# A change to a kernel

A Trainium2 kernel in raw Bass. Each change is traced through the code before it is run; then its result is given, and at the end why.

## The inputs

From the reference program:

~~~python
kernel_name = 'mk_dlrm_tower_d1_rec_r8_48d76f'
~~~

The reference program's inputs, by name, type and shape:

~~~text
dense_ctx: float32 [1024, 16]
ids: int32 [1024, 40]
tbl_0: float32 [1250, 64]
tbl_1: float32 [1250, 64]
tbl_2: float32 [1250, 64]
tbl_3: float32 [1000, 64]
tbl_4: float32 [125000, 64]
tbl_5: float32 [125000, 64]
tbl_6: float32 [1250, 64]
tbl_7: float32 [125000, 64]
tbl_8: float32 [1250, 64]
tbl_9: float32 [12500, 64]
tbl_10: float32 [12500, 64]
tbl_11: float32 [1250, 64]
tbl_12: float32 [12500, 64]
tbl_13: float32 [1000, 64]
tbl_14: float32 [12500, 64]
tbl_15: float32 [12500, 64]
tbl_16: float32 [12500, 64]
tbl_17: float32 [1000, 64]
tbl_18: float32 [12500, 64]
tbl_19: float32 [1000, 64]
tbl_20: float32 [1250, 64]
tbl_21: float32 [1000, 64]
tbl_22: float32 [1250, 64]
tbl_23: float32 [1250, 64]
tbl_24: float32 [1250, 64]
tbl_25: float32 [1250, 64]
tbl_26: float32 [1250, 64]
tbl_27: float32 [1000, 64]
tbl_28: float32 [1250, 64]
tbl_29: float32 [1250, 64]
tbl_30: float32 [1000, 64]
tbl_31: float32 [1250, 64]
tbl_32: float32 [1250, 64]
tbl_33: float32 [1250, 64]
tbl_34: float32 [1000, 64]
tbl_35: float32 [1250, 64]
tbl_36: float32 [1250, 64]
tbl_37: float32 [1000, 64]
tbl_38: float32 [1000, 64]
tbl_39: float32 [1000, 64]
W_top1: float32 [796, 512]
b_top1: float32 [512]
W_top2: float32 [512, 256]
b_top2: float32 [256]
W_top3: float32 [256, 1]
L0_rec_kernel: float32 [64, 780, 64]
~~~

## The kernel

This version passes the check below.

~~~python
from contextlib import ExitStack
import numpy as np
import concourse.bass as bass
from concourse import mybir
P = 128
FIELDS, EMBED, BATCH = 40, 64, 1024
DENSE, HID1, HID2 = 16, 512, 256
BLOCKS = FIELDS // 2
HALF = 512
HALVES = BATCH // HALF
BTILES = BATCH // P
QUAD = 4
GROUP = 16 * QUAD
CHUNK = 4
STEP_COLS = 2 * P
RAW_RING, X_RING, Y_RING = 4, 2, 8
R_RING, HL_RING = 3, 2
def pair_index(i, j):
    return i * (2 * FIELDS - i - 1) // 2 + (j - i - 1)
def plan():
    steps, tiles = [], []
    for n in range(BLOCKS):
        if n % 2:
            steps.append(("diag", n, n, len(tiles)))
            tiles.append([(2 * n - 2, 2 * n - 1), (2 * n, 2 * n + 1)])
        for m in range(n):
            steps.append(("full", n, m, len(tiles)))
            tiles.append([(2 * m, 2 * n), (2 * m + 1, 2 * n)])
            tiles.append([(2 * m, 2 * n + 1), (2 * m + 1, 2 * n + 1)])
    return steps, tiles
STEPS, TILES = plan()
NSTEPS, NTILES = len(STEPS), len(TILES)
CHUNKS = NSTEPS // CHUNK
QUADS = -(-NTILES // QUAD)
GROUPS = -(-NTILES // GROUP)
DENSE_ROW = P - DENSE
SEL = 32 - 2
assert NSTEPS % CHUNK == 0
def z_row(q):
    return q // GROUP, 32 * (q % QUAD) + 2 * ((q % GROUP) // QUAD)
def turn_steps():
    first = [next((s for s, x in enumerate(STEPS) if x[1] == n), 0) for n in range(BLOCKS)]
    out = [0, 0]
    for n in range(2, BLOCKS):
        ahead = 0 if n <= 6 else 2
        out.append(first[n] - ahead)
    return out
TURN = turn_steps()
def build(nc, dense_t, ids, tables, w1, b1, w2, b2, w3, kstream, consts, out):
    F32, F32R, I32 = mybir.dt.float32, mybir.dt.float32r, mybir.dt.int32
    ALU, ACT = mybir.AluOpType, mybir.ActivationFunctionType
    with ExitStack() as ctx:
        def sb(name, shape, dt=F32):
            return ctx.enter_context(nc.sbuf_tensor(name, shape, dt))
        def sem(name):
            return ctx.enter_context(nc.semaphore(name))
        cst = sb("cst", [P, P + SEL + 32])
        ident = cst[:, 0:P]
        sel = cst[:, P:P + SEL + 32]
        idx = sb("idx", [P, BTILES, FIELDS], I32)
        raw = sb("raw", [P, RAW_RING, BTILES, P])
        emb = sb("emb", [P, BLOCKS, BATCH])
        diag_emb = sb("diag_emb", [P, BATCH])
        x = sb("x", [P, X_RING, 2, BATCH], F32R)
        k_raw = sb("k_raw", [P, R_RING, CHUNK, STEP_COLS])
        k_hi = sb("k_hi", [P, HL_RING, CHUNK, STEP_COLS], F32R)
        k_lo = sb("k_lo", [P, HL_RING, CHUNK, STEP_COLS], F32R)
        y = sb("y", [P, Y_RING, BATCH])
        z = sb("z", [P, GROUPS, BATCH])
        w3_sb = sb("w3_sb", [P, HID2 // P])
        b1_sb = sb("b1_sb", [P, HID1 // P])
        b2_sb = sb("b2_sb", [P, HID2 // P])
        out_sb = y[0:1, 0, :]
        w1_sb = raw[:, :, :, :].rearrange("p r t c -> p (r t c)")[:, 0:GROUPS * HID1].rearrange(
            "p (g n) -> p g n", g=GROUPS)
        w2_sb = emb[:, BLOCKS - 1, :].rearrange("p (k n) -> p k n", n=HID2)
        h1 = emb[:, 0:HID1 // P, :]
        h2 = emb[:, HID1 // P:HID1 // P + HID2 // P, :]
        prod = [ctx.enter_context(nc.psum_tensor(f"prod{i}", [P, BATCH], F32)) for i in range(2)]
        zsum = ctx.enter_context(nc.psum_tensor("zsum", [P, BATCH], F32))
        turned = ctx.enter_context(nc.psum_tensor("turned", [P, BATCH], F32))
        idx_in = sem("idx_in")
        const_in = sem("const_in")
        small_in = sem("small_in")
        w1_in = sem("w1_in")
        w2_in = sem("w2_in")
        gathered = [sem(f"gathered{i}") for i in range(RAW_RING)]
        k_in = [sem(f"k_in{i}") for i in range(R_RING)]
        khi_ready = sem("khi_ready")
        klo_ready = sem("klo_ready")
        block_turned = sem("block_turned")
        emb_ready = sem("emb_ready")
        block_saved = sem("block_saved")
        xhi_ready = sem("xhi_ready")
        xlo_ready = sem("xlo_ready")
        prod_ready = sem("prod_ready")
        y_ready = sem("y_ready")
        quad_summed = sem("quad_summed")
        z_saved = sem("z_saved")
        h_acc = sem("h_acc")
        h_ready = sem("h_ready")
        out_done = sem("out_done")
        def steps_tiles(s):
            return STEPS[s][3] if s < NSTEPS else NTILES
        def tiles_before_block(n):
            return next((STEPS[s][3] for s in range(NSTEPS) if STEPS[s][1] >= n), NTILES)
        block = ctx.enter_context(nc.Block())
        @block.sync
        def _(sp):
            sp.dma_start(idx[:, :, :], ids.rearrange("(t p) f -> p t f", p=P)).then_inc(idx_in, 16)
            sp.dma_start(cst[:, :], consts).then_inc(const_in, 16)
            for c in range(CHUNKS):
                if c >= R_RING:
                    sp.wait_ge(klo_ready, c - R_RING + 1)
                for h in range(2):
                    sp.dma_start(k_raw[64 * h:64 * h + 64, c % R_RING, :, :],
                                 kstream[:, c, :, :]).then_inc(k_in[c % R_RING], 16)
                if c == 2:
                    sp.dma_start(z[DENSE_ROW:P, GROUPS - 1, :], dense_t).then_inc(small_in, 16)
                    sp.dma_start(w3_sb[:, :], w3).then_inc(small_in, 16)
                    sp.dma_start(b1_sb[:, :], b1).then_inc(small_in, 16)
                    sp.dma_start(b2_sb[:, :], b2).then_inc(small_in, 16)
            sp.wait_ge(block_turned, BLOCKS)
            sp.dma_start(w1_sb, w1).then_inc(w1_in, 16)
            sp.wait_ge(xlo_ready, 2 * BLOCKS)
            sp.dma_start(w2_sb, w2).then_inc(w2_in, 16)
            sp.wait_ge(h_ready, 2 * (HID1 // P + HID2 // P) + HALVES)
            sp.dma_start(out, out_sb).then_inc(out_done, 16)
            sp.wait_ge(out_done, 16)
        @block.gpsimd
        def _(pool):
            pool.wait_ge(idx_in, 16)
            for n in range(BLOCKS):
                if n >= RAW_RING:
                    pool.wait_ge(block_turned, n - RAW_RING + 1)
                for t in range(BTILES):
                    for f in range(2):
                        pool.indirect_dma_start(
                            raw[:, n % RAW_RING, t, EMBED * f:EMBED * (f + 1)], None, tables[2 * n + f],
                            bass.IndirectOffsetOnAxis(ap=idx[:, t, 2 * n + f:2 * n + f + 1], axis=0),
                        ).then_inc(gathered[n % RAW_RING], 16)
        @block.tensor
        def _(pe):
            pe.wait_ge(const_in, 16)
            def turn(n):
                pe.wait_ge(gathered[n % RAW_RING], 16 * 2 * BTILES * (n // RAW_RING + 1))
                if n:
                    pe.wait_ge(block_saved, n)
                for t in range(BTILES):
                    last = pe.transpose(turned[:, P * t:P * (t + 1)], raw[:, n % RAW_RING, t, :], ident)
                last.then_inc(block_turned, 1)
            def product(q, passes):
                if q >= 2:
                    pe.wait_ge(y_ready, q - 1)
                acc = prod[q % 2]
                for i, (w, mov) in enumerate(passes):
                    for h in range(HALVES):
                        last = pe.matmul(acc[:, HALF * h:HALF * (h + 1)], w, mov[:, HALF * h:HALF * (h + 1)],
                                         start=(i == 0), stop=(i == len(passes) - 1))
                last.then_inc(prod_ready, 1)
            def reduce_quad(k):
                tiles = range(QUAD * k, min(QUAD * (k + 1), NTILES))
                g, slot = QUAD * k // GROUP, (QUAD * k % GROUP) // QUAD
                if slot == 0 and g:
                    pe.wait_ge(z_saved, g)
                pe.wait_ge(y_ready, tiles[-1] + 1)
                for h in range(HALVES):
                    for q in tiles:
                        c = 32 * (q % QUAD)
                        last = pe.matmul(zsum[c:c + 32, HALF * h:HALF * (h + 1)],
                                         sel[:, SEL - 2 * slot:SEL - 2 * slot + 32],
                                         y[:, q % Y_RING, HALF * h:HALF * (h + 1)],
                                         start=(slot == 0), stop=(q + QUAD >= min(NTILES, GROUP * (g + 1))),
                                         tile_position=(0, c))
                last.then_inc(quad_summed, 1)
            turn(0)
            turn(1)
            quads = 0
            for s, (kind, n, m, q) in enumerate(STEPS):
                for nn in range(2, BLOCKS):
                    if TURN[nn] == s:
                        turn(nn)
                c = s // CHUNK
                if s % CHUNK == 0:
                    pe.wait_ge(klo_ready, c + 1)
                if s == 0 or STEPS[s - 1][1] != n:
                    pe.wait_ge(xlo_ready, 2 * n + 2)
                hi, lo = (k[:, c % HL_RING, s % CHUNK, :] for k in (k_hi, k_lo))
                if kind == "full":
                    for f in range(2):
                        cols = slice(P * f, P * (f + 1))
                        mov = x[:, n % X_RING, f, :]
                        product(q + f, [(hi[:, cols], mov), (lo[:, cols], mov)])
                else:
                    passes = []
                    for f in range(2):
                        cols = slice(P * f, P * (f + 1))
                        mov = x[:, (n - 1 + f) % X_RING, 1, :]
                        passes += [(hi[:, cols], mov), (lo[:, cols], mov)]
                    product(q, passes)
                done = steps_tiles(s + 1)
                while QUAD * (quads + 1) <= done - 2:
                    reduce_quad(quads)
                    quads += 1
            while quads < QUADS:
                reduce_quad(quads)
                quads += 1
            pe.wait_ge(small_in, 16 * 4)
            pe.wait_ge(w1_in, 16)
            pe.wait_ge(w2_in, 16)
            banks = [prod[0][:, 0:HALF], prod[0][:, HALF:], prod[1][:, 0:HALF], prod[1][:, HALF:]]
            accs = 0
            def layer(w, src, rows, h, k_tiles, out_rows, need):
                nonlocal accs
                pe.wait_ge(*need)
                if accs >= 4:
                    pe.wait_ge(h_ready, accs - 3)
                for k in range(k_tiles):
                    last = pe.matmul(banks[accs % 4][0:out_rows, :], w[:, k, rows],
                                     src[:, k, HALF * h:HALF * (h + 1)], start=(k == 0), stop=(k == k_tiles - 1))
                last.then_inc(h_acc, 1)
                accs += 1
            for h in range(HALVES):
                for m in range(HID1 // P):
                    layer(w1_sb, z, slice(P * m, P * (m + 1)), h, GROUPS, P, (z_saved, GROUPS))
            for h in range(HALVES):
                for m in range(HID2 // P):
                    layer(w2_sb, h1, slice(P * m, P * (m + 1)), h, HID1 // P, P, (h_ready, HID1 // P * (h + 1)))
            w3_v = w3_sb[:, :].rearrange("p (k o) -> p k o", o=1)
            for h in range(HALVES):
                layer(w3_v, h2, slice(0, 1), h, HID2 // P, 1, (h_ready, 2 * HID1 // P + HID2 // P * (h + 1)))
        @block.scalar
        def _(act):
            def split_k(c):
                act.wait_ge(k_in[c % R_RING], 32 * (c // R_RING + 1))
                if c >= HL_RING:
                    act.wait_ge(prod_ready, steps_tiles(CHUNK * (c - HL_RING + 1)))
                act.copy(k_hi[:, c % HL_RING, :, :], k_raw[:, c % R_RING, :, :]).then_inc(khi_ready, 1)
            def save_block(n):
                act.wait_ge(block_turned, n + 1)
                if n >= X_RING:
                    act.wait_ge(prod_ready, tiles_before_block(n - 1) + (n % 2 == 0))
                act.copy(emb[:, n, :], turned[:, :]).then_inc(emb_ready, 1)
                for f in range(2):
                    rows = slice(64 * f, 64 * f + 64)
                    act.copy(x[rows, n % X_RING, f, :], turned[rows, :]).then_inc(xhi_ready, 1)
                r = slice(64 * (n % 2), 64 * (n % 2) + 64)
                if n >= 2 and n % 2 == 0:
                    act.wait_ge(y_ready, tiles_before_block(n - 1) + 1)
                act.copy(diag_emb[r, :], turned[0:64, :]).then_inc(block_saved, 1)
            def save_z(g):
                act.wait_ge(quad_summed, min(GROUP // QUAD * (g + 1), QUADS))
                rows = P if g < GROUPS - 1 else DENSE_ROW
                act.copy(z[0:rows, g, :], zsum[0:rows, :]).then_inc(z_saved, 1)
            split_k(0)
            split_k(1)
            save_block(0)
            save_block(1)
            groups = 0
            for s in range(NSTEPS):
                if s % CHUNK == 2 and s // CHUNK + 1 >= 2 and s // CHUNK + 1 < CHUNKS:
                    split_k(s // CHUNK + 1)
                for nn in range(2, BLOCKS):
                    if TURN[nn] == s:
                        save_block(nn)
                while groups < GROUPS - 1 and GROUP * (groups + 1) <= steps_tiles(s + 1) - 4:
                    save_z(groups)
                    groups += 1
            while groups < GROUPS:
                save_z(groups)
                groups += 1
            banks = [prod[0][:, 0:HALF], prod[0][:, HALF:], prod[1][:, 0:HALF], prod[1][:, HALF:]]
            accs = 0
            for dst, bias, mtiles in ((h1, b1_sb, HID1 // P), (h2, b2_sb, HID2 // P)):
                for h in range(HALVES):
                    for m in range(mtiles):
                        act.wait_ge(h_acc, accs + 1)
                        act.activation(dst[:, m, HALF * h:HALF * (h + 1)], banks[accs % 4], ACT.Relu,
                                       bias=bias[:, m:m + 1]).then_inc(h_ready, 1)
                        accs += 1
            for h in range(HALVES):
                act.wait_ge(h_acc, accs + 1)
                act.copy(out_sb[:, HALF * h:HALF * (h + 1)], banks[accs % 4][0:1, :]).then_inc(h_ready, 1)
                accs += 1
        @block.vector
        def _(dve):
            def split_k(c):
                dve.wait_ge(khi_ready, c + 1)
                dve.tensor_tensor(k_lo[:, c % HL_RING, :, :], k_raw[:, c % R_RING, :, :],
                                  k_hi[:, c % HL_RING, :, :].bitcast(F32), ALU.subtract).then_inc(klo_ready, 1)
            def save_block(n):
                for f in range(2):
                    a, b = slice(64 * f, 64 * f + 64), slice(64 - 64 * f, 128 - 64 * f)
                    dve.wait_ge(emb_ready, n + 1)
                    dve.wait_ge(xhi_ready, 2 * n + f + 1)
                    dve.tensor_tensor(x[b, n % X_RING, f, :], emb[a, n, :], x[a, n % X_RING, f, :].bitcast(F32),
                                      ALU.subtract).then_inc(xlo_ready, 1)
            def multiply(q, e):
                dve.wait_ge(prod_ready, q + 1)
                if q >= Y_RING:
                    dve.wait_ge(quad_summed, (q - Y_RING) // QUAD + 1)
                dve.tensor_tensor(y[:, q % Y_RING, :], prod[q % 2][:, :], e, ALU.mult).then_inc(y_ready, 1)
            split_k(0)
            split_k(1)
            save_block(0)
            save_block(1)
            for s, (kind, n, m, q) in enumerate(STEPS):
                if s % CHUNK == 2 and s // CHUNK + 1 >= 2 and s // CHUNK + 1 < CHUNKS:
                    split_k(s // CHUNK + 1)
                for nn in range(2, BLOCKS):
                    if TURN[nn] == s:
                        save_block(nn)
                if kind == "full":
                    dve.wait_ge(emb_ready, m + 1)
                    for f in range(2):
                        multiply(q + f, emb[:, m, :])
                else:
                    dve.wait_ge(block_saved, n + 1)
                    multiply(q, diag_emb[:, :])
def kernel(**inputs):
    import concourse.bacc as bacc
    from concourse.bass_utils import run_bass_kernel_spmd
    a = {k: np.asarray(v) for k, v in inputs.items()}
    K = a["L0_rec_kernel"]
    kstream = np.zeros((EMBED, NSTEPS, 2, 2, EMBED), K.dtype)
    for s, (kind, n, m, q) in enumerate(STEPS):
        if kind == "full":
            for f in range(2):
                for r in range(2):
                    kstream[:, s, f, r] = K[:, pair_index(*TILES[q + f][r])]
        else:
            for f in range(2):
                kstream[:, s, f, f] = K[:, pair_index(*TILES[q][f])]
    kstream = kstream.reshape(EMBED, CHUNKS, CHUNK, STEP_COLS)
    W1 = a["W_top1"]
    w1 = np.zeros((P, GROUPS, HID1), W1.dtype)
    for q, pairs in enumerate(TILES):
        g, row = z_row(q)
        for r in range(2):
            w1[row + r, g] = W1[pair_index(*pairs[r])]
    w1[DENSE_ROW:, GROUPS - 1] = W1[-DENSE:]
    consts = np.zeros((P, P + SEL + 32), np.float32)
    consts[:, 0:P] = np.eye(P, dtype=np.float32)
    for r in range(2):
        consts[64 * r:64 * r + 64, P + SEL + r] = 1.0
    def chunks(w, n):
        return np.ascontiguousarray(w.reshape(n, P, -1).transpose(1, 0, 2))
    arrays = {
        "dense_t": np.ascontiguousarray(a["dense_ctx"].T),
        "ids": a["ids"],
        "w1": w1,
        "b1": np.ascontiguousarray(a["b_top1"].reshape(-1, P).T),
        "w2": chunks(a["W_top2"], HID1 // P),
        "b2": np.ascontiguousarray(a["b_top2"].reshape(-1, P).T),
        "w3": np.ascontiguousarray(a["W_top3"].reshape(-1, P).T),
        "kstream": kstream,
        "consts": consts,
    }
    for f in range(FIELDS):
        arrays[f"tbl_{f}"] = a[f"tbl_{f}"]
    nc = bacc.Bacc("TRN2", target_bir_lowering=False, num_devices=1)
    h = {k: nc.dram_tensor(k, v.shape, mybir.dt.from_np(v.dtype), kind="ExternalInput").ap()
         for k, v in arrays.items()}
    out = nc.dram_tensor("out", (BATCH, 1), mybir.dt.float32, kind="ExternalOutput").ap()
    build(nc, h["dense_t"], h["ids"], [h[f"tbl_{f}"] for f in range(FIELDS)], h["w1"], h["b1"], h["w2"],
          h["b2"], h["w3"], h["kstream"], h["consts"], out.rearrange("b o -> o b"))
    got = run_bass_kernel_spmd(nc, [arrays], core_ids=[0])
    return got.results[0]["out"]
~~~

## The check

Each version is built for the chip and then run in the instruction-level simulator with its race detector on. The run must end, and the outputs must be finite and agree with the reference within bounds. A version can fail by a data race, a semaphore race, a deadlock, NaN or inf, wrong values, a read of memory that it has not written, or a refusal by the build. The simulator fills memory that was never written with NaN and refuses most reads of bytes that still belong to an earlier tile. The race detector takes semaphore waits and drains, with what follows from them, as order. Queue order serves between TensorE's matmuls and transposes, except in the row-tile case below; on another engine it does not order a compute instruction's write after an earlier compute instruction's read, whatever the distance. It also counts as data races, when nothing orders them, two engines on one PSUM bank and 32-partition quadrant, reads included; two matmuls from different row tiles of one tiling mode into one bank and quadrant; and two Pool instructions in which different Q7 cores both read or both write the same 16 partitions, the cores being counted from each operand's start partition. A wait on an engine's compute instruction covers its earlier compute instructions. Most reads of SBUF or PSUM bytes last written under another tensor's name are refused, padding included.

## Change 1, to the kernel above

~~~diff
--- before.py
+++ after.py
@@ -38,14 +38,33 @@
 assert NSTEPS % CHUNK == 0
 def z_row(q):
     return q // GROUP, 32 * (q % QUAD) + 2 * ((q % GROUP) // QUAD)
+def sum_place(i):
+    return QUAD * (i // HALVES) + QUAD + 1 + 2 * (i % HALVES)
+AHEAD = 4
+X_POOL = 10
 def turn_steps():
     first = [next((s for s, x in enumerate(STEPS) if x[1] == n), 0) for n in range(BLOCKS)]
     out = [0, 0]
     for n in range(2, BLOCKS):
-        ahead = 0 if n <= 6 else 2
+        ahead = 0 if n <= 6 else 2 if n < X_POOL else AHEAD
         out.append(first[n] - ahead)
     return out
 TURN = turn_steps()
+K_POOL = 12
+X_POOL = 10
+CALM = 36
+PER_STEP = 2
+def gather_plan():
+    out = [[] for _ in range(NSTEPS)]
+    units = [(n, t, f) for n in range(RAW_RING, BLOCKS) for t in range(BTILES) for f in range(2)]
+    for s in range(NSTEPS):
+        while units and TURN[units[0][0] - RAW_RING] <= s and (s < CALM or len(out[s]) < PER_STEP):
+            out[s].append(units.pop(0))
+    assert not units
+    for s, us in enumerate(out):
+        assert all(s < TURN[n] or s < CALM for n, _, _ in us)
+    return out
+GATHERS = gather_plan()
 def build(nc, dense_t, ids, tables, w1, b1, w2, b2, w3, kstream, consts, out):
     F32, F32R, I32 = mybir.dt.float32, mybir.dt.float32r, mybir.dt.int32
     ALU, ACT = mybir.AluOpType, mybir.ActivationFunctionType
@@ -95,7 +114,7 @@
         xlo_ready = sem("xlo_ready")
         prod_ready = sem("prod_ready")
         y_ready = sem("y_ready")
-        quad_summed = sem("quad_summed")
+        half_summed = sem("half_summed")
         z_saved = sem("z_saved")
         h_acc = sem("h_acc")
         h_ready = sem("h_ready")
@@ -127,18 +146,49 @@
             sp.wait_ge(h_ready, 2 * (HID1 // P + HID2 // P) + HALVES)
             sp.dma_start(out, out_sb).then_inc(out_done, 16)
             sp.wait_ge(out_done, 16)
+        def split_weights(eng, c):
+            eng.wait_ge(khi_ready, c + 1)
+            eng.tensor_tensor(k_lo[:, c % HL_RING, :, :], k_raw[:, c % R_RING, :, :],
+                              k_hi[:, c % HL_RING, :, :].bitcast(F32), ALU.subtract).then_inc(klo_ready, 1)
+        def split_block(eng, n, in_turn=False):
+            eng.wait_ge(emb_ready, n + 1)
+            for f in range(2):
+                a, b = slice(64 * f, 64 * f + 64), slice(64 - 64 * f, 128 - 64 * f)
+                eng.wait_ge(xhi_ready, 2 * n + f + 1)
+                if f and in_turn:
+                    eng.wait_ge(xlo_ready, 2 * n + 1)
+                eng.tensor_tensor(x[b, n % X_RING, f, :], emb[a, n, :], x[a, n % X_RING, f, :].bitcast(F32),
+                                  ALU.subtract).then_inc(xlo_ready, 1)
         @block.gpsimd
         def _(pool):
+            def gather(n, t, f):
+                pool.indirect_dma_start(
+                    raw[:, n % RAW_RING, t, EMBED * f:EMBED * (f + 1)], None, tables[2 * n + f],
+                    bass.IndirectOffsetOnAxis(ap=idx[:, t, 2 * n + f:2 * n + f + 1], axis=0),
+                ).then_inc(gathered[n % RAW_RING], 16)
             pool.wait_ge(idx_in, 16)
-            for n in range(BLOCKS):
-                if n >= RAW_RING:
-                    pool.wait_ge(block_turned, n - RAW_RING + 1)
+            for n in range(RAW_RING):
                 for t in range(BTILES):
                     for f in range(2):
-                        pool.indirect_dma_start(
-                            raw[:, n % RAW_RING, t, EMBED * f:EMBED * (f + 1)], None, tables[2 * n + f],
-                            bass.IndirectOffsetOnAxis(ap=idx[:, t, 2 * n + f:2 * n + f + 1], axis=0),
-                        ).then_inc(gathered[n % RAW_RING], 16)
+                        gather(n, t, f)
+            k_split = x_split = 0
+            for s in range(NSTEPS):
+                c = s // CHUNK + 1
+                if s % CHUNK == 2 and max(2, K_POOL) <= c < CHUNKS:
+                    if x_split:
+                        pool.wait_ge(xlo_ready, 2 * x_split)
+                    split_weights(pool, c)
+                    k_split = c + 1
+                for nn in range(max(2, X_POOL), BLOCKS):
+                    if TURN[nn] == s:
+                        if k_split:
+                            pool.wait_ge(klo_ready, k_split)
+                        split_block(pool, nn, True)
+                        x_split = nn + 1
+                for n, t, f in GATHERS[s]:
+                    if (t, f) == (0, 0):
+                        pool.wait_ge(block_turned, n - RAW_RING + 1)
+                    gather(n, t, f)
         @block.tensor
         def _(pe):
             pe.wait_ge(const_in, 16)
@@ -158,24 +208,28 @@
                         last = pe.matmul(acc[:, HALF * h:HALF * (h + 1)], w, mov[:, HALF * h:HALF * (h + 1)],
                                          start=(i == 0), stop=(i == len(passes) - 1))
                 last.then_inc(prod_ready, 1)
-            def reduce_quad(k):
+            def reduce_quad(k, h):
                 tiles = range(QUAD * k, min(QUAD * (k + 1), NTILES))
                 g, slot = QUAD * k // GROUP, (QUAD * k % GROUP) // QUAD
                 if slot == 0 and g:
-                    pe.wait_ge(z_saved, g)
+                    pe.wait_ge(z_saved, HALVES * (g - 1) + h + 1)
                 pe.wait_ge(y_ready, tiles[-1] + 1)
-                for h in range(HALVES):
-                    for q in tiles:
-                        c = 32 * (q % QUAD)
-                        last = pe.matmul(zsum[c:c + 32, HALF * h:HALF * (h + 1)],
-                                         sel[:, SEL - 2 * slot:SEL - 2 * slot + 32],
-                                         y[:, q % Y_RING, HALF * h:HALF * (h + 1)],
-                                         start=(slot == 0), stop=(q + QUAD >= min(NTILES, GROUP * (g + 1))),
-                                         tile_position=(0, c))
-                last.then_inc(quad_summed, 1)
+                for q in tiles:
+                    c = 32 * (q % QUAD)
+                    last = pe.matmul(zsum[c:c + 32, HALF * h:HALF * (h + 1)],
+                                     sel[:, SEL - 2 * slot:SEL - 2 * slot + 32],
+                                     y[:, q % Y_RING, HALF * h:HALF * (h + 1)],
+                                     start=(slot == 0), stop=(q + QUAD >= min(NTILES, GROUP * (g + 1))),
+                                     tile_position=(0, c))
+                last.then_inc(half_summed, 1)
+            def reduce_due(q, sums):
+                while sum_place(sums) == q:
+                    reduce_quad(sums // HALVES, sums % HALVES)
+                    sums += 1
+                return sums
             turn(0)
             turn(1)
-            quads = 0
+            sums = 0
             for s, (kind, n, m, q) in enumerate(STEPS):
                 for nn in range(2, BLOCKS):
                     if TURN[nn] == s:
@@ -191,6 +245,7 @@
                         cols = slice(P * f, P * (f + 1))
                         mov = x[:, n % X_RING, f, :]
                         product(q + f, [(hi[:, cols], mov), (lo[:, cols], mov)])
+                        sums = reduce_due(q + f, sums)
                 else:
                     passes = []
                     for f in range(2):
@@ -198,13 +253,10 @@
                         mov = x[:, (n - 1 + f) % X_RING, 1, :]
                         passes += [(hi[:, cols], mov), (lo[:, cols], mov)]
                     product(q, passes)
-                done = steps_tiles(s + 1)
-                while QUAD * (quads + 1) <= done - 2:
-                    reduce_quad(quads)
-                    quads += 1
-            while quads < QUADS:
-                reduce_quad(quads)
-                quads += 1
+                    sums = reduce_due(q, sums)
+            while sums < HALVES * QUADS:
+                reduce_quad(sums // HALVES, sums % HALVES)
+                sums += 1
             pe.wait_ge(small_in, 16 * 4)
             pe.wait_ge(w1_in, 16)
             pe.wait_ge(w2_in, 16)
@@ -222,7 +274,7 @@
                 accs += 1
             for h in range(HALVES):
                 for m in range(HID1 // P):
-                    layer(w1_sb, z, slice(P * m, P * (m + 1)), h, GROUPS, P, (z_saved, GROUPS))
+                    layer(w1_sb, z, slice(P * m, P * (m + 1)), h, GROUPS, P, (z_saved, HALVES * (GROUPS - 1) + h + 1))
             for h in range(HALVES):
                 for m in range(HID2 // P):
                     layer(w2_sb, h1, slice(P * m, P * (m + 1)), h, HID1 // P, P, (h_ready, HID1 // P * (h + 1)))
@@ -248,10 +300,13 @@
                 if n >= 2 and n % 2 == 0:
                     act.wait_ge(y_ready, tiles_before_block(n - 1) + 1)
                 act.copy(diag_emb[r, :], turned[0:64, :]).then_inc(block_saved, 1)
-            def save_z(g):
-                act.wait_ge(quad_summed, min(GROUP // QUAD * (g + 1), QUADS))
+            def last_sum(i):
+                return HALVES * (min(GROUP // QUAD * (i // HALVES + 1), QUADS) - 1) + i % HALVES
+            def save_z(i):
+                g, h = i // HALVES, slice(HALF * (i % HALVES), HALF * (i % HALVES + 1))
+                act.wait_ge(half_summed, last_sum(i) + 1)
                 rows = P if g < GROUPS - 1 else DENSE_ROW
-                act.copy(z[0:rows, g, :], zsum[0:rows, :]).then_inc(z_saved, 1)
+                act.copy(z[0:rows, g, h], zsum[0:rows, h]).then_inc(z_saved, 1)
             split_k(0)
             split_k(1)
             save_block(0)
@@ -263,10 +318,10 @@
                 for nn in range(2, BLOCKS):
                     if TURN[nn] == s:
                         save_block(nn)
-                while groups < GROUPS - 1 and GROUP * (groups + 1) <= steps_tiles(s + 1) - 4:
+                while groups < HALVES * GROUPS and sum_place(last_sum(groups)) < steps_tiles(s + 1):
                     save_z(groups)
                     groups += 1
-            while groups < GROUPS:
+            while groups < HALVES * GROUPS:
                 save_z(groups)
                 groups += 1
             banks = [prod[0][:, 0:HALF], prod[0][:, HALF:], prod[1][:, 0:HALF], prod[1][:, HALF:]]
@@ -284,32 +339,22 @@
                 accs += 1
         @block.vector
         def _(dve):
-            def split_k(c):
-                dve.wait_ge(khi_ready, c + 1)
-                dve.tensor_tensor(k_lo[:, c % HL_RING, :, :], k_raw[:, c % R_RING, :, :],
-                                  k_hi[:, c % HL_RING, :, :].bitcast(F32), ALU.subtract).then_inc(klo_ready, 1)
-            def save_block(n):
-                for f in range(2):
-                    a, b = slice(64 * f, 64 * f + 64), slice(64 - 64 * f, 128 - 64 * f)
-                    dve.wait_ge(emb_ready, n + 1)
-                    dve.wait_ge(xhi_ready, 2 * n + f + 1)
-                    dve.tensor_tensor(x[b, n % X_RING, f, :], emb[a, n, :], x[a, n % X_RING, f, :].bitcast(F32),
-                                      ALU.subtract).then_inc(xlo_ready, 1)
             def multiply(q, e):
                 dve.wait_ge(prod_ready, q + 1)
                 if q >= Y_RING:
-                    dve.wait_ge(quad_summed, (q - Y_RING) // QUAD + 1)
+                    dve.wait_ge(half_summed, HALVES * ((q - Y_RING) // QUAD + 1))
                 dve.tensor_tensor(y[:, q % Y_RING, :], prod[q % 2][:, :], e, ALU.mult).then_inc(y_ready, 1)
-            split_k(0)
-            split_k(1)
-            save_block(0)
-            save_block(1)
+            split_weights(dve, 0)
+            split_weights(dve, 1)
+            split_block(dve, 0)
+            split_block(dve, 1)
             for s, (kind, n, m, q) in enumerate(STEPS):
-                if s % CHUNK == 2 and s // CHUNK + 1 >= 2 and s // CHUNK + 1 < CHUNKS:
-                    split_k(s // CHUNK + 1)
-                for nn in range(2, BLOCKS):
+                c = s // CHUNK + 1
+                if s % CHUNK == 2 and 2 <= c < min(K_POOL, CHUNKS):
+                    split_weights(dve, c)
+                for nn in range(2, min(X_POOL, BLOCKS)):
                     if TURN[nn] == s:
-                        save_block(nn)
+                        split_block(dve, nn)
                 if kind == "full":
                     dve.wait_ge(emb_ready, m + 1)
                     for f in range(2):
~~~

### Trace

1. Hunks in order.
 - `sum_place`, `AHEAD`, `X_POOL`; `turn_steps` turns blocks from 10 on four steps early instead of two.
 - `K_POOL = 12`, the first chunk that Pool splits; `CALM`, `PER_STEP`, `gather_plan`: the order of the gathers into `raw`.
 - `quad_summed` becomes `half_summed`, two increments per quad.
 - `split_weights(eng, c)` and `split_block(eng, n, in_turn)` replace the DVE-only functions. Pool takes chunks 12 to 49 and blocks 10 to 19, with cross-waits on `xlo_ready` and `klo_ready`.
 - `reduce_quad(k, h)` sums one half, placed by `reduce_due`.
 - The first layer's `z_saved` need is now per half. `save_z(i)` copies half a group.
 - DVE keeps chunks 0 to 11, blocks 0 to 9 and all multiplies.

2. Constants. NSTEPS = 200, NTILES = 390, CHUNKS = 50, QUADS = 98, GROUPS = 7. First steps of blocks 7 to 19: 24, 32, 40, 50, 60, 72, 84, 98, 112, 128, 144, 162, 180. `TURN` is therefore 22, 30, 38 for blocks 7 to 9, then 46, 56, 68, 80, 94, 108, 124, 140, 158, 176. `X_POOL` is set before the call `TURN = turn_steps()` and again to the same value.

3. Gather plan. Blocks 4 and 5 go at step 0, 6 at 2, and so on up to 12 at 30. Block 13 goes two per step at 38 to 45, 14 at 46 to 53, 19 at 108 to 115. All are placed, before `TURN[n]`, so both asserts hold. Can `raw` be overwritten before it is turned? The `(0, 0)` unit waits `block_turned >= n - 3`; block 14 waits for 11, so block 10 has left slot 2. Later units of a block follow that wait on Pool's queue.

4. The earlier turn and x's two slots. `save_block(10)` at step 46 writes `x[:, 0]`; its readers are block 8 and the diagonal of block 9. `tiles_before_block(n - 1) + (n % 2 == 0)` demands both. At n = 11 block 9's products are demanded, and block 10 has no diagonal. For `diag_emb`, the even block waits for the multiply of diagonal n - 1, and the following odd block's copy comes after that wait on ACT. `turned` is guarded by `block_saved`.

5. Two engines on `klo_ready`: can Pool's increment for chunk 12 arrive before DVE's for chunk 11? DVE issues chunk 11 at step 42. Pool's chunk 12 waits `khi_ready >= 13`. ACT's `split_k(12)` waits for `prod_ready >= steps_tiles(44)`. The last product of step 43 waits `y_ready >= q - 1`, which needs both multiplies of step 42, and those are after DVE's chunk 11. The chain DVE, PE, ACT, Pool orders the increments, so no wait can be met by the wrong one.

6. Two engines on `xlo_ready`. Pool's block 10 waits `emb_ready >= 11`. ACT raises that after `prod_ready` covers the diagonal of block 9, and PE ran that product only after `xlo_ready >= 20`. DVE's twenty increments precede Pool's first.

7. Q7 cores. `split_weights` spans 0 to 127, so core 4 has partition 64. `split_block` operands starting at 64 put core 0 there. These pairs would conflict unordered. At step 46: chunk 12, then `klo_ready >= 13`, then block 10 with f = 0, then `xlo_ready >= 21`, then f = 1. At step 50 chunk 13 waits `xlo_ready >= 22`. At step 56 block 11 waits `klo_ready >= 15` after chunk 14 at 54. The Trainium skill's GPSIMD page says Pool order does not order cores and asks for such a completion wait; each alternation has one. Consecutive `split_weights` calls use the same cores for the same partitions. The gathers follow a split without a wait, but they are DMAs writing `raw` and reading `idx`, which no split touches.

8. Operands on Pool. All are SBUF fp32 or the F32R tiles already used, the two inputs start on the same partition, and no PSUM is touched. Chunk slot reuse: `k_lo[c % 2]` is free because `khi_ready` follows `prod_ready` for chunk c - 2. `k_raw` is reloaded only after `klo_ready >= c - 2`, which step 5 showed to be in order. `k_hi` is overwritten only after products that waited for `klo_ready`.

9. Half sums. Places: i = 0 at tile 5, 1 at 7, 2 at 9; quad 15 at 65 and 67; i = 192 at 389. The trailing loop does 193 to 195. All places are odd and every q is visited once, so `reduce_due` never skips. At place 4k+5 the wait is `y_ready >= 4k+4`, and multiply 4k+3 needs 2(k-1) half sums, the last placed at 4k-1. Product 4k+6 needs multiply 4k+4, which needs 2k, last placed at 4k+3. No cycle. The final multiply, 389, needs 192, complete at place 387.

10. y reuse: multiply q waits for both halves of quad (q-8)//4, so no half is lost. Starts: each half of `zsum` is 512 fp32, one bank. The PSUM page of the Trainium skill gives the zero region as the bank and the written quadrants, so slot 0 of one half leaves the other alone.

11. `save_z(0)` waits `half_summed >= 31`, i = 30 being quad 15's first half. PE may then write the other half, a different bank. Quad 16, half 0 waits `z_saved >= 1`, half 1 waits 2; group 6 waits 11 and 12. ACT saves at the end of the step holding tile 65, before anything PE needs for tile 69, so no deadlock. Group 6 is saved after the loop.

12. Layers. Half 0 needs `z_saved >= 13`, half 1 needs 14; ACT copies in that order. PE has finished all sums, hence all multiplies, so the prod banks and emb rows 0 to 5 are free. `w2` loads over emb block 19 after `xlo_ready >= 40`, past Pool's last read; multiplies read only up to block 18.

13. Pool as a blocking queue. At step s its waits need PE and ACT no further than step s. PE needs chunk 12 at step 48 (split at 46), block 10 at 50 (split at 46), and block 14's gathers at 94 (issued by 53). DVE dropped its split waits, but each multiply still waits for `prod_ready` and for `emb_ready` or `block_saved`. The last trips, chunk 49 at 194 and block 19 at 176, fit alike.

14. Weighing. The riskiest new access is Pool's shifted-partition `split_block` beside `split_weights`, closed by `pool.wait_ge(klo_ready, k_split)` and `pool.wait_ge(xlo_ready, 2 * x_split)`. The handover of two semaphores is closed by steps 5 and 6. No fault was found; the forecast is that the version passes, with some doubt left on how gathers beside Pool compute are judged.

Verdict before the run: it passes the check (chance of passing: 84 in 100).

### Result

The version failed with a data race.

~~~text
RaceCondition: Serialization hazard (Pool instruction with Q7 core 4 reading SBUF partitions 64-79 then Pool instruction with Q7 core 0 reading SBUF partitions 64-79): the earlier instruction completes at semaphore $108 >= 768 and engine Pool has only waited for $108 >= 512 when the current instruction issues; two Q7 cores both reading, or both writing, the same 16 SBUF partitions at the same time can corrupt data and hang the Pool engine (seen on trn2 hardware). Make the Pool engine wait for the earlier instruction's completion before it issues the current one.
Earlier instruction:
I-798 :  PL DMACopy out=[dt.float32@raw_set+4032:[[4096, 128], [1, 64]]] in=[dt.float32@tbl_23_set:[[64, 1250], [1, 64]], dt.int32@idx_set+303:[[320, 128], [1, 1]], R[Pool_last_index_796]] queue=qPoolDynamic mode=Copy oob_is_err=True cce_op=AluOpType.bypass single_packet=False ant_dge_precooked=False  update:S[gathered3]+=16
Current instruction:
I-905 :  PL TensorTensor wait:S[xlo_ready]>=21 out=[dt.float32r@x_set+1024:[[4096, 64], [1, 1024]]] in=[dt.float32@emb_set+1320960:[[20480, 64], [1, 1024]], dt.float32@x_set+263168:[[4096, 64], [1, 1024]]] op=AluOpType.subtract  update:S[xlo_ready]++1
~~~

## Trying a fix

The earlier instruction is the last gather of block 11: `tbl_23`, `idx` offset 303 = 7*40 + 23, completing at `gathered3` 3*256 = 768. Pool knows only 512, from `turn(7)`. Its Q7 core 4 reads `idx` partitions 64-79. The current instruction is `split_block(pool, 10, True)` with f = 1, whose inputs start at partition 64, so core 0 reads 64-79. Moving the split to Pool set this off; step 7 wrongly excused the gathers. The reverse has the same slip: at step 46 block 14's gathers follow that f = 1 split without `xlo_ready >= 22`. A repair must await all issued gathers before each Pool `split_block`, and its completion before later gathers. `split_weights` starts at 0, so its cores agree with a gather's; waits around `split_block` suffice.

~~~diff
--- before.py
+++ after.py
@@ -182,8 +182,11 @@
                 for nn in range(max(2, X_POOL), BLOCKS):
                     if TURN[nn] == s:
+                        for j in range(nn, min(nn + RAW_RING, BLOCKS)):
+                            pool.wait_ge(gathered[j % RAW_RING], 16 * 2 * BTILES * (j // RAW_RING + 1))
                         if k_split:
                             pool.wait_ge(klo_ready, k_split)
                         split_block(pool, nn, True)
                         x_split = nn + 1
+                        pool.wait_ge(xlo_ready, 2 * x_split)
                 for n, t, f in GATHERS[s]:
                     if (t, f) == (0, 0):
~~~

At `TURN[nn]` blocks up to nn + 3 are fully issued: block 13 by step 45, 14 by 53, 19 by 115. The ring waits therefore ask for exactly what was issued and cannot deadlock; later increments follow them on Pool. Near the end the missing ring was awaited by an earlier split. The `xlo_ready` wait covers the reverse order. The remaining risk is a fault that this message hid, such as the handover of two semaphores; the chains recounted there hold. Chance of passing: 88 in 100.

The patched version passed the check.

The run confirms the simulator's side only, since the patched version was not run on a chip. The waits cure the fault in both directions, split after gather and gather after split, though neither was tested alone. The `j = nn` wait adds nothing, since `emb_ready` already follows that block's turn. What is given up is overlap on Pool: f = 0 waits too, and block nn + 4's gathers wait for the split. The words "before each Pool `split_block`" ask for more than the rule does: the inputs of f = 0 start at partition 0, so its cores agree with a gather's index reads, and the message names f = 1 and not the f = 0 issued before it. A wait before f = 1 would do for the gathers.

## Why change 1 failed

The deciding rule is in the check's text: two Pool instructions in which different Q7 cores both read, or both write, the same 16 partitions need an order, whatever tensors the bytes belong to. Before the change Pool's queue held only gathers, all starting at partition 0, and DVE did the splits. The message tells of corruption and hangs on trn2. The Trainium skill's DMA page places SWDGE descriptor generation on cores 0-1, and that core 4 reads the index is taken from the message.

The trace in hindsight. Step 7 closed the pairs of splits rightly, then dismissed the gathers: "they are DMAs writing `raw` and reading `idx`, which no split touches." That assumed that shared bytes were needed, although the check speaks of "the same 16 partitions". It also looked only at a gather after a split, not at a split after a gather.

The trace's own plan held the answer. Step 3 puts blocks 11 and 12 at steps no later than 30 and block 13 at 38 to 45, while step 2 turns block 11 at 56. At step 46 no turn, and so no wait implied through one, could vouch for block 11's gathers. Listing Pool's waits shows none on `gathered`.

The two waits that step 14 names do close `split_block` beside `split_weights`. They leave `split_block` beside the gathers open, so its "No fault was found" and its forecast were wrong, though its remaining doubt pointed at the right place. The handovers of steps 5 and 6 and the places of step 9 hold on recount.

To carry over. When compute with operands starting off partition 0 moves to Pool beside indirect gathers, compare the 16-partition shares of each Q7 core, index reads included, and where different cores both read, or both write, one share, look for a wait on completion in both directions; disjoint tensors do not clear the pair.
